# A change to a kernel

A Trainium2 kernel in Tile. Each change is traced through the code before it is run; then its result is given, and at the end why.

## The inputs

From the reference program:

~~~python
kernel_name = 'mk_gnn_ffn_d1_gnn_r8_1ae234'
~~~

The reference program's inputs, by name, type and shape:

~~~text
x: float32 [6250, 512]
src: int32 [100000]
dst: int32 [100000]
edge_attr_8: float32 [100000, 8]
L0_gnn_Wq: float32 [512, 512]
L0_gnn_bq: float32 [512]
L0_gnn_Wk: float32 [512, 512]
L0_gnn_bk: float32 [512]
L0_gnn_Wv: float32 [512, 512]
L0_gnn_bv: float32 [512]
L0_gnn_Wo: float32 [512, 512]
L0_gnn_bo: float32 [512]
L0_ffn_Wa: float32 [3, 160, 160]
L0_ffn_ba: float32 [3, 160]
L0_ffn_Ws: float32 [3, 160, 160]
L0_ffn_bs: float32 [3, 160]
~~~

## The kernel

This version passes the check below. Parts that the changes do not touch are left out, as marked.

~~~python
import math
from contextlib import ExitStack
from functools import partial
import concourse.bass as bass
import concourse.tile as tile
from concourse import mybir
from concourse.ap import dram_disjoint_views
from concourse._compat import with_exitstack
F32 = mybir.dt.float32
I32 = mybir.dt.int32
BF16 = mybir.dt.bfloat16
AF = mybir.ActivationFunctionType
OP = mybir.AluOpType
AX = mybir.AxisListType
ET = mybir.EngineType
PSUM = bass.MemoryType.PSUM
DRAM = bass.MemoryType.DRAM
P = 128
# ... lines 19 to 21 left out
LOB = 17
OFF = 2048
LOM = (1 << LOB) - 1
ROW = 9
GB = 4
# ... lines 27 to 32 left out
CG = 16
@with_exitstack
def gnn_ffn_kernel(
    ctx: ExitStack, tc: tile.TileContext,
    x, src, dst, edge_attr, Wq, bq, Wk, bk, Wv, bv, Wo, bo, Wa, ba, Ws, bs, out,
):
    nc = tc.nc
    N, D = x.shape
    E = src.shape[0]
    H = edge_attr.shape[1]
    DK = D // H
    KC = D // P
    GE = Wa.shape[1]
# ... lines 46 to 68 stand in the diff
    nc.vector.tensor_copy(part, part_i)
    ident = ctile([P, P], "ident")
# ... lines 71 to 82 stand in the diff
    over_i = ctile([1, 1], "over_i", I32)
    def on_all(a, start, n):
        return bass.AP(tensor=a.tensor, offset=a.offset + start, ap=[[0, P], [1, n]])
    def gather(dst_t, table, idx):
        nc.gpsimd.indirect_dma_start(
            out=dst_t, out_offset=None, in_=table,
            in_offset=bass.IndirectOffsetOnAxis(ap=idx, axis=0))
    ow = ctx.enter_context(tc.tile_pool(name="ow", bufs=1))
    wo = ctile([P, KC, D], "wo", pool=ow)
    wq = ctile([P, KC, D], "wq", pool=ow)
    S3 = (0, 32, 64)
    ones3 = ctile([65, P], "ones3", BF16, pool=ow)
    nc.vector.memset(ones3, 1.0)
    bq3 = ctile([65, D], "bq3", BF16, pool=ow)
    bo3 = ctile([66, D], "bo3", BF16, pool=ow)
    some3 = [ctile([P, 66], f"some{i}", pool=ow) for i in range(2)]
    for t in some3:
        nc.vector.memset(t, 0.0)
        for i in S3:
# ... lines 102 to 124 stand in the diff
        nc.vector.tensor_tensor(ov[:, :, 0, :], av[:, :, 0, :], av[:, :, 1, :], op=OP.min)
        nc.vector.tensor_tensor(ov[:, :, 1, :], av[:, :, 0, :], av[:, :, 1, :], op=OP.max)
    def flip_rows(a, o, m):
        av, ov = a.rearrange("p (h m) -> p h m", m=m), o.rearrange("p (h m) -> p h m", m=m)
        h = m // 2
# ... lines 130 to 138 stand in the diff
            nonlocal cur
            for i, (f, l) in enumerate(todo):
                f(v[cur], v[1 - cur], l)
                cur = 1 - cur
                tick(len(todo) - 1 - i)
        def falling(n):
            return [(sort_rows, 1 << j) for j in range(n - 1, -1, -1)]
        nlb = nl.bit_length() - 1
        steps(lv, [st_ for k in range(1, nlb + 1)
                   for st_ in [(flip_rows, 1 << k)] + falling(k - 1)])
        for d in range(1, nh.bit_length()):
            for j0 in range(0, nj, 4):
# ... lines 151 to 202 stand in the diff
        alt_i = ctile([P, 1], "alt_i", I32, pool=sp)
# ... lines 204 to 233 stand in the diff
        def nrows(b):
            return min(P, N - b * P)
# ... lines 236 to 242 stand in the diff
            wkv[nm] = ctile([P, KC, D], "w" + nm, pool=wp)
            nc.sync.dma_start(wkv[nm], w.rearrange("(c p) n -> p c n", p=P))
        bk3 = ctile([65, D], "bk3", BF16, pool=wp)
        def load_row(row):
            t = np2.tile([65, D], F32, tag="row", name="row", bufs=2)
            nc.gpsimd.memset(t, 0.0)
            for i in S3:
                nc.sync.dma_start(t[i:i + 1], row.rearrange("(o n) -> o n", o=1))
# ... lines 251 to 268 stand in the diff
            jk = np2.tile([P, D], F32, tag="jk", name="jk", bufs=1)
            nc.scalar.activation(jk[:r], xts[b][:r], AF.Copy, scale=-1.0 / D,
                                 accum_out=mean[:r, b:b + 1])
# ... lines 272 to 282 stand in the diff
            r = nrows(b)
            xn = np2.tile([P, D], F32, tag="xn", name="xn", bufs=4)
            xt = xts.pop(b)
            nc.sync.dma_start(xx_d[b * P:b * P + r, :D], xt[:r])
            nc.scalar.activation(xn[:r], xt[:r], AF.Identity, bias=shft[:r, b:b + 1],
                                 scale=rstd[:r, b:b + 1])
            nc.sync.dma_start(xx_d[b * P:b * P + r, D:], xn[:r])
            return xn
        def turn(b, xn):
            r = nrows(b)
            pt = nps.tile([P, KC, P], F32, tag="tr", name="tr")
            for c in range(KC):
                nc.tensor.transpose(pt[:, c, :r], xn[:r, c * P:(c + 1) * P], ident[:r, :r])
# ... lines 296 to 310 stand in the diff
                    xnT[b + 1] = turn(b + 1, xn.pop(b + 1))
                    yield
                kvt = np2.tile([P, 2 * D], F32, tag="kvt", name="kvt", bufs=6)
                for i, nm_ in enumerate("kv"):
                    pm = nps.tile([P, D], F32, tag="mm", name="pm", bufs=4)
                    for c in range(KC):
                        nc.tensor.matmul(pm[:r], xnT[b][:, c, :r], wkv[nm_][:, c, :],
                                         start=(c == 0), stop=(i == 1 and c == KC - 1))
                        if c < KC - 1 or i == 0:
                            yield
# ... lines 321 to 344 stand in the diff
        eg = eg_cm.__enter__()
        full = edge_attr[:(P - 1) * CE].rearrange("(p c) h -> p c h", c=CE)
        rec_v = rec_d[1:].rearrange("(p c) k -> p c k", p=P)
        dfull = dst[:(P - 1) * CE].rearrange("(p c) -> p c", c=CE)
        def load_edges(c0):
            c1 = min(c0 + CB, CE)
            bt = eg.tile([P, CB, H], F32, tag="bt", name="bt")
            dt_ = eg.tile([P, CB], I32, tag="dt", name="dt")
# ... lines 353 to 356 left out
            for p0, p1 in PARTS:
                nc.sync.dma_start(bt[p0:p1, :c1 - c0], full[p0:p1, c0:c1])
                nc.sync.dma_start(dt_[p0:p1, :c1 - c0], dfull[p0:p1, c0:c1])
            if last:
                r0 = (P - 1) * CE + c0
# ... lines 362 to 364 left out
                    "(p c) -> p c", p=1))
            return bt, dt_, c0, c1
        def load_step(s, w):
            wn = eg.tile([P, 2, GE], F32, tag="wn", name="wn")
# ... lines 369 to 375 stand in the diff
            if N < NP:
                nc.sync.dma_start(xx_d[N:], zr[:NP - N])
            nc.sync.dma_start(rec_d[0:1, :], zr[0:1, :ROW])
            yield
            chunks = list(range(0, CE, CB))
            cur = load_edges(chunks[0])
            for i in range(6):
                yield
            for i in range(len(chunks)):
                nxt = load_edges(chunks[i + 1]) if i + 1 < len(chunks) else None
                for _ in range(5):
                    yield
                bt, dt_, c0, c1 = cur
                R = eg.tile([P, CB, ROW], F32, tag="R", name="R")
                nc.scalar.copy(R[:, :c1 - c0, 1:], bt[:, :c1 - c0])
                nc.gpsimd.tensor_copy(R.bitcast(I32)[:, :c1 - c0, 0], dt_[:, :c1 - c0])
                nc.sync.dma_start(rec_v[:, c0:c1], R[:, :c1 - c0])
                cur = nxt
# ... lines 394 to 396 left out
            bqt = load_row(bq)
            bor = ctile([1, D], "bor", pool=wp)
            nc.sync.dma_start(bor, bo.rearrange("(o n) -> o n", o=1))
            bv3 = ctile([P, KC, 66], "bv3", pool=wp)
            nc.gpsimd.memset(bv3, 0.0)
            bvc = ctile([P, KC], "bvc", pool=wp)
            with nc.allow_non_contiguous_dma(reason="a small vector"):
                nc.sync.dma_start(bvc, bv.rearrange("(c p) -> p c", p=P))
            one3 = ctile([1, 66], "one3", pool=wp)
# ... lines 406 to 410 left out
            for s, (w, b_) in enumerate(((Wa, ba), (Ws, bs))):
                for p_ in range(2):
                    c = 2 * s + p_
                    cl = slice(c * R2, (c + 1) * R2)
                    with nc.allow_non_contiguous_dma(reason="a few columns of small matrices"):
                        for f0, col in ((0, 0), (2, 35)):
                            fr = slice(4 * p_ + f0, 4 * p_ + f0 + 2)
                            wc = w[0, :, col:col + 2].rearrange("o i -> i o")
                            nc.sync.dma_start(w0[fr, c * P:(c + 1) * P], wc[:, :P])
                            nc.sync.dma_start(
                                w0[fr, NC4 * P + c * R2:NC4 * P + (c + 1) * R2], wc[:, P:])
                        wc = w[2, 100:102, :].rearrange("o i -> i o")
                        nc.sync.dma_start(w2[:, c, 2 * c:2 * c + 2], wc[:P])
                        nc.sync.dma_start(w2[cl, NC4, 2 * c:2 * c + 2], wc[P:])
                        for l, bt in ((0, b0), (1, b1)):
                            bc = b_[l].rearrange("(p n) -> p n", n=1)
                            nc.sync.dma_start(bt[:, c:c + 1], bc[:P])
                            nc.sync.dma_start(bt[cl, NC4:], bc[P:])
                        nc.sync.dma_start(b2[:, c, :], on_all(b_, 2 * GE + 100, 2))
                    yield
            for _ in range(6):
                yield
            pb = nps.tile([P, D], F32, tag="tr", name="pb")
            for c in range(KC):
                nc.tensor.matmul(pb[:66], bv3[:, c, :], wo[:, c, :], start=(c == 0), stop=False)
# ... lines 436 to 442 stand in the diff
                for ic, (i0, ni) in enumerate(((0, P), (P, R2))):
                    nc.tensor.transpose(pt[ic][:ni, :P], wn[:, 0, i0:i0 + ni], ident)
                    nc.tensor.transpose(pt[ic][:ni, P:GE], wn[:R2, 1, i0:i0 + ni], ident[:R2, :R2])
                nc.scalar.copy(w1mm[s], pt[0][:, :P])
                for p_ in range(2):
                    c = 2 * s + p_
                    cl = slice(c * R2, (c + 1) * R2)
                    nc.scalar.copy(w1ml[c][:, cl], pt[0][:, P:GE])
# ... lines 451 to 459 stand in the diff
            count[1] += units
            while count[1] >= 1:
                count[1] -= 1
# ... lines 463 to 556 stand in the diff
            nc.gpsimd.memset(cap[:, bl[0]:bl[-1] + 1], float(c))
        dm_i = ctile([1, NB], "dm_i", I32, pool=sp)
        nc.vector.tensor_scalar(dm_i, pk_i[0:1, :NB], LOB, None, op0=OP.logical_shift_right)
        dm = ctile([1, NB], "dm", pool=sp)
        nc.vector.tensor_scalar(dm, dm_i, -1.0, 63.0, op0=OP.mult, op1=OP.add)
# ... lines 562 to 570 stand in the diff
        over = nc.values_load(over_i[0:1, 0:1], min_val=0, max_val=1,
                              skip_runtime_bounds_check_because="it is the result of a comparison")
    main = dict(reuse_waits="tile")
    ap_ = ctx.enter_context(tc.tile_pool(name="ap", bufs=2, **main))
    kvp = ctx.enter_context(tc.tile_pool(name="kvp", bufs=11, **main))
    o2 = ctx.enter_context(tc.tile_pool(name="o2", bufs=1, **main))
    ops = ctx.enter_context(tc.tile_pool(name="ops", bufs=2, space=PSUM, **main))
    def decode(kg, first, C, f0, t, nbuf, ids=None):
        kgi = kg.bitcast(I32)
        fl = ap_.tile([P, first + C], I32, tag="fl" + t, name="fl", bufs=min(nbuf, 2))
        nc.vector.tensor_scalar(fl, kgi, LOB, None, op0=OP.logical_shift_right)
        if ids is not None:
            nc.vector.tensor_copy(f0, fl[:, 0:1])
            nc.vector.tensor_scalar(ids, fl[:, 0:1], float(-OFF), None, op0=OP.add)
        neg = ap_.tile([P, C], F32, tag="neg" + t, name="neg", bufs=nbuf)
        nc.vector.tensor_scalar(neg, fl[:, first:], f0, NEG, op0=OP.not_equal, op1=OP.mult)
        eid = ap_.tile([P, C], I32, tag="eid" + t, name="eid", bufs=nbuf)
        nc.vector.tensor_scalar(eid, kgi[:, first:], LOM, None, op0=OP.bitwise_and)
        return neg, eid
    turn_ = [0, 0]
    assert CG * H <= P
    pp = ops.tile([P, 2 * P], F32, tag="pp", name="pp", bufs=1)
    def softmax(lg, rec, neg, m0):
        n = lg.shape[1]
        nc.vector.scalar_tensor_tensor(lg, lg, SCALE, rec[:, :, 1:], op0=OP.mult, op1=OP.add)
        nc.vector.tensor_tensor(lg, lg, neg[:, :, None].to_broadcast([P, n, H]), op=OP.add)
# ... lines 597 to 602 left out
        nc.vector.tensor_tensor(lg, lg, m[:, None, :].to_broadcast([P, n, H]), op=OP.subtract)
# ... lines 604 to 607 left out
        nc.scalar.copy(p_ps, lg)
        cor = None
        if m0 is not None:
            cor = ap_.tile([P, H], F32, tag="cor", name="cor", bufs=3)
            nc.vector.tensor_tensor(cor, m0, m, op=OP.subtract)
            nc.scalar.activation(cor, cor, AF.Exp)
        return m, cor, p_ps
    def total(lg, cor, den0):
        den = ap_.tile([P, H], F32, tag="den", name="den", bufs=3)
        nc.vector.tensor_reduce(den, lg.rearrange("p c h -> p h c"), AX.X, OP.add)
        if cor is not None:
            nc.vector.tensor_tensor(den0, den0, cor, op=OP.mult)
            nc.vector.tensor_tensor(den, den, den0, op=OP.add)
        return den
    def heads(t):
# ... lines 623 to 625 left out
        nc.vector.tensor_tensor(y, y, heads(p_y), op=OP.add)
    def divide(y, sums, den, p_y):
        turn_[0] ^= 1
        some = some3[turn_[0]]
# ... lines 630 to 640 left out
    def project(xg, s_):
        pt = ops.tile([P, KC, P], F32, tag="tr", name="tr", bufs=1)
# ... lines 643 to 650 left out
        nc.tensor.matmul(q, ones3, bq3, start=False, stop=True)
# ... lines 652 to 665 left out
    def attend_out(y, some, xg, x1, mv):
        pt = ops.tile([P, KC, P], F32, tag="tr", name="tr", bufs=1)
# ... lines 668 to 679 left out
        nc.tensor.matmul(pm, sT, bo3, start=False, stop=True)
# ... lines 681 to 684 left out
        st = o2.tile([P, 6], F32, tag="st", name="st", bufs=2)
        nc.vector.bn_stats(st, x1)
        nc.vector.bn_aggr(mv, st)
    def alu(x1, mv, n):
# ... lines 689 to 697 left out
        xn = o2.tile([P, GB, P], F32, tag="xn", name="xn")
# ... lines 699 to 709 left out
        nm = o2.tile([P, GB, 4], F32, tag="nm", name="nm")
# ... lines 711 to 722 left out
        pf = ops.tile([P, D], F32, tag="tr", name="pf", bufs=1)
# ... lines 724 to 762 left out
        py = ops.tile([P, D], F32, tag="mm", name="py")[:, :GB * 8].rearrange(
            "p (j s k) -> p j s k", s=2, k=4)
# ... lines 765 to 807 left out
    st = {}
# ... lines 809 to 813 left out
        st[b] = dict(kg=kg)
    def read_keys(b):
        C = CAP[ORDER[b]]
        t, nbuf = ("0", 1) if b == 0 else ("", LA + 3)
        f0 = ap_.tile([P, 1], F32, tag="f0", name="f0")
        neg, eid = decode(st[b]["kg"], 1, C, f0, t, nbuf, ids=nid[:, b:b + 1])
        rec = ap_.tile([P, C, ROW], F32, tag="rec" + t, name="rec", bufs=min(nbuf, LA + 2))
        st[b].update(neg=neg, rec=rec, eid=eid)
# ... lines 822 to 848 left out
    def run(g):
        while alus and g in alus and g is not alus[0]:
            run(alus[0])
        for _ in g:
# ... lines 853 to 856 left out
    def group_end(g, n):
        x1, mv, _ = groups[g]
        for _ in alu(x1, mv, n):
            yield
        for _ in range(4):
# ... lines 862 to 874 left out
    def part_end(b, i, parts, p_y, cor, den):
# ... lines 876 to 890 left out
        some = divide(y, y if i else heads(p_y), den, p_y)
# ... lines 892 to 895 left out
        x1, mv, _ = groups[g]
        for _ in attend_out(y, some, s_["xg"], x1[:, b - g], mv[:, b - g]):
# ... lines 898 to 902 left out
    waiting = []
    def sums(b, i, parts, dot, cor, p_ps, kvs, n_):
# ... lines 905 to 915 left out
        going.append(ends[b])
    with tc.manual_schedule(engines={ET.PE, ET.Activation, ET.DVE, ET.Pool}):
# ... lines 918 to 923 left out
        run(project(st[0]["xg"], st[0]))
        for b in range(NB):
            C = CAP[ORDER[b]]
            s_ = st[b]
# ... lines 928 to 930 left out
            for i in range(parts):
# ... lines 932 to 935 left out
                for s in range(s0, s1, 2):
                    n = min(2, s1 - s)
                    kvt = kvp.tile([P, 2, 2 * D], F32, tag="kv", name="kv")
                    for k in range(n):
                        gather(kvt[:, k, :], kv_d, rec[:, s + k, 0:1].bitcast(I32))
                    kvs.append((kvt, n, s - s0))
# ... lines 942 to 948 left out
                    if s == s0 + 2 and i == 0 and b + 1 < NB:
                        pj = project(st[b + 1]["xg"], st[b + 1])
# ... lines 951 to 960 left out
                waiting.append(partial(sums, b, i, parts, dot, cor, p_ps, kvs, n_))
            if b + 1 < NB:
                run(pj)
        for f in waiting:
# ... lines 965 to 992 stand in the diff
        s_ = {}
        run(project(xg, s_))
        q = s_["q"]
# ... lines 996 to 1001 left out
        rounds = nc.values_load(
            nr_i[0:1, 0:1], min_val=1, max_val=-(-E // CG),
            skip_runtime_bounds_check_because="no node has more edges than there are")
        with tc.For_i(0, rounds, 1):
            nc.vector.tensor_scalar(pc, pc, 1.0, float(NK - CG), op0=OP.add, op1=OP.min)
            kg = ap_.tile([P, CG], F32, tag="kg", name="kgg", bufs=3)
            gather(kg, words, pc)
            nc.vector.tensor_scalar(pc, pc, float(CG - 1), None, op0=OP.add)
            neg, eid = decode(kg, 0, CG, f0, "", LA + 3)
            rec = ap_.tile([P, CG, ROW], F32, tag="rec", name="recg", bufs=LA + 2)
            for s in range(CG):
                gather(rec[:, s, :], rec_d, eid[:, s:s + 1])
            dot = ap_.tile([P, CG, H], F32, tag="dot", name="dotg", bufs=2)
            kvs = []
            for s in range(0, CG, 2):
                kvt = kvp.tile([P, 2, 2 * D], F32, tag="kv", name="kvg")
                for i in range(2):
                    gather(kvt[:, i, :], kv_d, rec[:, s + i, 0:1].bitcast(I32))
                kvs.append((kvt, 2, s))
# ... lines 1021 to 1025 left out
            p_y = ops.tile([P, D], F32, tag="p_y", name="p_yg")
            for kvt, n, s in kvs:
                weigh(kvt, n, dot, p_ps, s, False)
                for j in range(n):
                    nc.tensor.matmul(p_y, ident, kvt[:, j, D:], start=(s + j == 0),
                                     stop=(s + j == CG - 1))
            add_to(y, p_y, cor)
        some = divide(y, y, den, ops.tile([P, D], F32, tag="p_y", name="p_yr"))
        mv = o2.tile([P, GB, 2], F32, tag="mv", name="mv", bufs=2)
        x1 = o2.tile([P, GB, D], F32, tag="x1", name="x1", bufs=2)
        run(attend_out(y, some, xg, x1[:, 0], mv[:, 0]))
# ... lines 1037 to 1045 stand in the diff
    import numpy as _np
    import concourse.bacc as _bacc
    import concourse.tile as _tile
    from concourse import mybir as _mybir
# ... lines 1050 to 1052 left out
    for name in _INS:
        a = _np.ascontiguousarray(inputs[name])
        arrays[f"in_{name}_dram"] = a
        args.append(nc.dram_tensor(f"in_{name}_dram", a.shape, _mybir.dt.from_np(a.dtype), kind="ExternalInput").ap())
    shape = inputs["x"].shape
    args.append(nc.dram_tensor("out_0_dram", shape, _mybir.dt.float32, kind="ExternalOutput").ap())
# ... lines 1059 to 1062 left out
~~~

## The check

Each version is built for the chip and then run in the instruction-level simulator with its race detector on. The run must end, and the outputs must be finite and agree with the reference within bounds. A version can fail by a data race, a semaphore race, a deadlock, NaN or inf, wrong values, a read of memory that it has not written, or a refusal by the build. The simulator fills memory that was never written with NaN and refuses most reads of bytes that still belong to an earlier tile. Tile gives a tile its slot at its first write; tiles of one tag take their slots in the order in which the code first writes them, while other ready work may be reordered; a deadlock over slots is found when the kernel is built.

## Change 1, to the kernel above

~~~diff
--- before.py
+++ after.py
@@ -46,23 +46,26 @@
     assert D == 512 and H == 8 and GE == 160
     NB = -(-N // P)
     NP = NB * P
+    LASTR = N - (NB - 1) * P
     CE = -(-E // P)
     REM = E - (P - 1) * CE
     LO = 1024
     NK = P * LO
+    Q = E + N
+    XR = Q // LO + 1
     assert 0 < REM <= CE and CE + NB <= LO and NB <= 64 and P * CE < LOM and NP + OFF < (1 << 14)
+    assert XR + 16 <= P and 0 < LASTR < P
     assert len(CAP) == NB and sorted(ORDER) == list(range(NB)) and N > (NB - 1) * P
     SCALE = 1.0 / math.sqrt(DK)
     PARTS = ((0, 112), (112, P - 1))
-    LASTR = N - (NB - 1) * P
     const = ctx.enter_context(tc.tile_pool(name="const", bufs=1))
     dram = ctx.enter_context(tc.tile_pool(name="dram", bufs=1, space=DRAM))
     def ctile(shape, name, dt=F32, pool=const):
         return pool.tile(shape, dt, tag=name, name=name)
+    part_i = ctile([P, 1], "part_i", I32)
+    nc.gpsimd.iota(part_i, pattern=[[0, 1]], base=0, channel_multiplier=1)
     iota_i = ctile([P, P], "iota_i", I32)
     nc.gpsimd.iota(iota_i, pattern=[[1, P]], base=0, channel_multiplier=0)
-    part_i = ctile([P, 1], "part_i", I32)
-    nc.gpsimd.iota(part_i, pattern=[[0, 1]], base=0, channel_multiplier=1)
     iota = ctile([P, P], "iota")
     nc.vector.tensor_copy(iota, iota_i)
     part = ctile([P, 1], "part")
@@ -71,12 +74,12 @@
     nc.vector.tensor_scalar(ident, iota, part, None, op0=OP.is_equal)
     eps = ctile([P, 1], "eps")
     nc.vector.memset(eps, EPS)
+    warm = ctile([P, 1], "warm")
+    nc.scalar.activation(warm, eps, AF.Sqrt)
     kv_d = ctile([N, 2 * D], "kv_d", pool=dram)
     xx_d = ctile([NP, 2 * D], "xx_d", pool=dram)
     rec_d = ctile([P * CE + 1, ROW], "rec_d", pool=dram)
     sorted_d = ctile([NK], "sorted_d", pool=dram)
-    deg_d = ctile([NP], "deg_d", I32, pool=dram)
-    pos_d = ctile([64 * P], "pos_d", I32, pool=dram)
     words = sorted_d.rearrange("(m n) -> m n", n=1)
     pos_i = ctile([P, 64], "pos_i", I32)
     nid = ctile([P, NB], "nid", I32)
@@ -102,23 +105,7 @@
             nc.vector.memset(t[:, i + 1:i + 2], 1.0)
     R2 = GE - P
     NC4 = 4
-    def zeros(shape, name):
-        t = ctile(shape, name, pool=ow)
-        nc.gpsimd.memset(t, 0.0)
-        return t
-    w0 = zeros([8, (NC4 + 1) * P], "w0")
-    w2 = zeros([P, NC4 + 1, 2 * NC4], "w2")
-    b0 = ctile([P, NC4 + 1], "b0", pool=ow)
-    b1 = ctile([P, NC4 + 1], "b1", pool=ow)
-    b2 = ctile([P, NC4, 2], "b2", pool=ow)
-    w1mm = [ctile([P, P], f"w1mm{s}", pool=ow) for s in range(2)]
-    w1ml = [zeros([P, P], f"w1ml{c}") for c in range(NC4)]
-    w1lm = [zeros([P, P], f"w1lm{c}") for c in range(NC4)]
-    w1ll = zeros([P, P], "w1ll")
-    wgt_i = ctile([P, 4, 16], "wgt_i", I32, pool=ow)
-    nc.gpsimd.iota(wgt_i, pattern=[[0, 4], [-1, 16]], base=16, channel_multiplier=0)
     wgt = ctile([P, 4 * 16], "wgt", pool=ow)
-    nc.vector.tensor_copy(wgt, wgt_i.rearrange("p g k -> p (g k)"))
     def sort_rows(a, o, l):
         pat = "p (h w l) -> p h w l"
         av, ov = a.rearrange(pat, w=2, l=l), o.rearrange(pat, w=2, l=l)
@@ -130,9 +117,9 @@
         nc.vector.tensor_tensor(ov[:, :, :h], av[:, :, :h], av[:, :, m - 1:h - 1:-1], op=OP.min)
         nc.vector.tensor_tensor(ov[:, :, h:], av[:, :, h:], av[:, :, h - 1::-1], op=OP.max)
     def sort_all(bufs, nh, nl, sgn, alt, psum, tick):
-        nj = max(nl // P, 1)
+        nj, w = max(nl // P, 1), min(nl, P)
         lv = [b[:nh, :nl] for b in bufs]
-        hv = [b[:, :nj * nh] for b in bufs]
+        hv = [b[:w, :nj * nh] for b in bufs]
         nc.vector.tensor_scalar(lv[1], lv[0], alt[:nh], None, op0=OP.mult)
         cur = 1
         def steps(v, todo):
@@ -151,52 +138,55 @@
                 j1 = min(j0 + 4, nj)
                 pt = psum.tile([P, 4 * P], F32, tag="st", name="st")
                 for j in range(j0, j1):
-                    nc.tensor.transpose(pt[:, (j - j0) * nh:(j - j0 + 1) * nh],
-                                        lv[cur][:, j * P:(j + 1) * P], ident[:nh, :nh])
+                    nc.tensor.transpose(pt[:w, (j - j0) * nh:(j - j0 + 1) * nh],
+                                        lv[cur][:, j * w:(j + 1) * w], ident[:nh, :nh])
                 nc.vector.tensor_tensor(
                     hv[1 - cur][:, j0 * nh:j1 * nh].rearrange("p (j h) -> p j h", h=nh),
-                    pt[:, :(j1 - j0) * nh].rearrange("p (j h) -> p j h", h=nh),
-                    sgn[:, d - 1, None, :nh].to_broadcast([P, j1 - j0, nh]), op=OP.mult)
+                    pt[:w, :(j1 - j0) * nh].rearrange("p (j h) -> p j h", h=nh),
+                    sgn[:w, d - 1, None, :nh].to_broadcast([w, j1 - j0, nh]), op=OP.mult)
             cur = 1 - cur
             steps(hv, falling(d))
             for j0 in range(0, nj, 4):
                 j1 = min(j0 + 4, nj)
                 pt = psum.tile([P, 4 * P], F32, tag="st", name="st")
                 for j in range(j0, j1):
-                    nc.tensor.transpose(pt[:nh, (j - j0) * P:(j - j0 + 1) * P],
-                                        hv[cur][:, j * nh:(j + 1) * nh], ident)
-                nc.vector.tensor_copy(lv[1 - cur][:, j0 * P:j1 * P], pt[:nh, :(j1 - j0) * P])
+                    nc.tensor.transpose(pt[:nh, (j - j0) * w:(j - j0 + 1) * w],
+                                        hv[cur][:, j * nh:(j + 1) * nh], ident[:w, :w])
+                nc.vector.tensor_copy(lv[1 - cur][:, j0 * w:j1 * w], pt[:nh, :(j1 - j0) * w])
             cur = 1 - cur
             steps(lv, falling(nlb))
-        return lv[cur]
+        return lv[cur], lv[1 - cur]
     with tc.tile_pool(name="sort", bufs=1, side="right") as sp, \
             tc.tile_pool(name="node", bufs=1, side="right") as wp, \
             tc.tile_pool(name="node2", bufs=2, side="right") as np2, \
             tc.tile_pool(name="sps", bufs=2, space=PSUM) as sps, \
             tc.tile_pool(name="nps", bufs=2, space=PSUM) as nps, \
-            ExitStack() as ctx2, \
             tc.manual_schedule(engines={ET.PE, ET.Activation, ET.DVE, ET.Pool, ET.SP}):
         key = [ctile([P, LO], f"key{i}", pool=sp) for i in range(2)]
         ki = key[0].bitcast(I32)
-        src_i = ctile([P, LO], "src_i", I32, pool=sp)
+        src_i = ctile([P, CE], "src_i", I32, pool=sp)
         sfull = src[:(P - 1) * CE].rearrange("(p c) -> p c", c=CE)
         for p0, p1 in PARTS:
-            nc.sync.dma_start(src_i[p0:p1, :CE], sfull[p0:p1])
-        nc.sync.dma_start(src_i[P - 1:, :CE], src[E - CE:].rearrange("(p c) -> p c", p=1))
-        nc.gpsimd.iota(src_i[:, CE:CE + NB], pattern=[[P, NB]], base=0, channel_multiplier=1)
-        nc.gpsimd.memset(src_i[:, CE + NB:], NP)
+            nc.sync.dma_start(src_i[p0:p1], sfull[p0:p1])
+        nc.sync.dma_start(src_i[P - 1:], src[E - CE:].rearrange("(p c) -> p c", p=1))
         num_i = ctile([P, CE], "num_i", I32, pool=sp)
         nc.gpsimd.iota(num_i, pattern=[[1, CE]], base=1, channel_multiplier=CE)
         col_i = ctile([P, CE], "col_i", I32, pool=sp)
         nc.gpsimd.iota(col_i, pattern=[[1, CE]], base=0, channel_multiplier=0)
+        nc.gpsimd.iota(ki[:, CE:CE + NB], pattern=[[P, NB]], base=OFF, channel_multiplier=1)
+        nc.gpsimd.memset(ki[:, CE + NB:], ((NP + OFF) << LOB) + 1)
         twice = ctile([P, 1], "twice", pool=sp)
         nc.vector.tensor_scalar(twice, part, float(P - 1), float(CE - REM), op0=OP.is_equal,
                                 op1=OP.mult)
         nc.vector.tensor_scalar(num_i, num_i, twice, None, op0=OP.subtract)
         nc.vector.tensor_scalar(col_i, col_i, twice, float(NP + OFF), op0=OP.is_lt, op1=OP.mult)
-        nc.vector.tensor_scalar(ki[:, CE:], src_i[:, CE:], float(OFF), None, op0=OP.add)
-        nc.vector.tensor_scalar(ki[:, CE:], ki[:, CE:], LOB, None, op0=OP.logical_shift_left)
-        nc.vector.scalar_tensor_tensor(ki[:, :CE], src_i[:, :CE], float(OFF), col_i,
+        none = ctile([P, 1], "none", I32, pool=sp)
+        nc.vector.tensor_scalar(none, part, float(LASTR), None, op0=OP.is_ge)
+        nc.vector.tensor_scalar(ki[:, CE:CE + NB], ki[:, CE:CE + NB], LOB, None,
+                                op0=OP.logical_shift_left)
+        nc.vector.tensor_tensor(ki[:, CE + NB - 1:CE + NB], ki[:, CE + NB - 1:CE + NB], none,
+                                op=OP.bitwise_or)
+        nc.vector.scalar_tensor_tensor(ki[:, :CE], src_i, float(OFF), col_i,
                                        op0=OP.add, op1=OP.max)
         nc.vector.tensor_scalar(ki[:, :CE], ki[:, :CE], LOB, None, op0=OP.logical_shift_left)
         nc.vector.tensor_tensor(ki[:, :CE], ki[:, :CE], num_i, op=OP.bitwise_or)
@@ -204,30 +194,42 @@
         nc.vector.tensor_scalar(alt_i, part_i, 1, None, op0=OP.bitwise_and)
         alt = ctile([P, 1], "alt", pool=sp)
         nc.vector.tensor_scalar(alt, alt_i, -2.0, 1.0, op0=OP.mult, op1=OP.add)
-        gray = ctile([P, P], "gray", I32, pool=sp)
-        nc.vector.tensor_scalar(gray, iota_i, 1, None, op0=OP.logical_shift_right)
-        nc.vector.tensor_tensor(gray, gray, iota_i, op=OP.bitwise_xor)
         sgn = ctile([P, 7, P], "sgn", pool=sp)
-        bit = ctile([P, 7, P], "bit", I32, pool=sp)
-        for d in range(7):
-            nc.vector.tensor_scalar(bit[:, d], gray, d, 1, op0=OP.logical_shift_right,
-                                    op1=OP.bitwise_and)
-        nc.vector.tensor_scalar(sgn, bit, -2.0, 1.0, op0=OP.mult, op1=OP.add)
+        nc.gpsimd.memset(sgn, 1.0)
+        for d in range(6):
+            nc.gpsimd.memset(sgn[:, d].rearrange("p (h w l) -> p h w l", w=4, l=1 << d)[:, :, 1:3],
+                             -1.0)
+        nc.gpsimd.memset(sgn[:, 6, P // 2:], -1.0)
+        down = ctile([P, LO], "down", I32, pool=sp)
+        nc.gpsimd.iota(down, pattern=[[-1, LO]], base=LO, channel_multiplier=0)
         SG = 7
-        NG = -(-NB // SG)
-        RUN = 512
-        NR = LO // RUN
-        nn_i = ctile([P, NB], "nn_i", I32, pool=sp)
-        nc.gpsimd.iota(nn_i, pattern=[[P, NB]], base=OFF, channel_multiplier=1)
-        skey = ctile([P, NB], "skey", I32, pool=sp)
-        begin_i = ctile([P, NG], "begin_i", I32, pool=sp)
-        nc.gpsimd.iota(begin_i, pattern=[[SG * P, NG]], base=OFF, channel_multiplier=0)
-        begin = ctile([P, NG], "begin", pool=sp)
-        nc.gpsimd.tensor_copy(begin, begin_i)
-        one_b = ctile([P, 1], "one_b", BF16, pool=sp)
-        nc.gpsimd.memset(one_b, 1.0)
+        SEG, ROWN = 64, 72
+        first = ctile([P, LO // SEG * 8], "first", pool=sp)
+        first2 = ctile([P, LO // SEG * 8], "first2", pool=sp)
+        seen_n = ctile([P, ROWN + 1], "seen_n", pool=sp)
+        nc.gpsimd.memset(seen_n, 0.0)
+        over_r = ctile([P, P], "over_r", pool=sp)
+        nc.gpsimd.memset(over_r, 0.0)
+        onef = ctile([P, 1], "onef", pool=sp)
+        nc.gpsimd.memset(onef, 1.0)
+        wgt_i = ctile([P, 4, 16], "wgt_i", I32, pool=sp)
+        nc.gpsimd.iota(wgt_i, pattern=[[0, 4], [-1, 16]], base=16, channel_multiplier=0)
+        nc.gpsimd.tensor_copy(wgt, wgt_i.rearrange("p g k -> p (g k)"))
+        def zeros(shape, name):
+            t = ctile(shape, name, pool=ow)
+            nc.gpsimd.memset(t, 0.0)
+            return t
+        w0 = zeros([8, (NC4 + 1) * P], "w0")
+        w2 = zeros([P, NC4 + 1, 2 * NC4], "w2")
+        b0 = ctile([P, NC4 + 1], "b0", pool=ow)
+        b1 = ctile([P, NC4 + 1], "b1", pool=ow)
+        b2 = ctile([P, NC4, 2], "b2", pool=ow)
+        w1mm = [ctile([P, P], f"w1mm{s}", pool=ow) for s in range(2)]
+        w1ml = [zeros([P, P], f"w1ml{c}") for c in range(NC4)]
+        w1lm = [zeros([P, P], f"w1lm{c}") for c in range(NC4)]
+        w1ll = zeros([P, P], "w1ll")
         xts = {}
-        mean, rstd, shft = [ctile([P, NG * SG], nm, pool=wp) for nm in ("mean", "rstd", "shft")]
+        mean, rstd, shft = [ctile([P, NB], nm, pool=wp) for nm in ("mean", "rstd", "shft")]
         if NB * P > N:
             nc.gpsimd.memset(rstd, 1.0)
             nc.gpsimd.memset(mean, 0.0)
@@ -236,7 +238,7 @@
         def load_x(b):
             xts[b] = np2.tile([P, D], F32, tag="xt", name="xt", bufs=3 * SG)
             nc.sync.dma_start(xts[b][:nrows(b)], x[b * P:b * P + nrows(b)])
-        for b in range(SG):
+        for b in range(2):
             load_x(b)
         wkv = {}
         for nm, w in (("k", Wk), ("v", Wv)):
@@ -251,18 +253,21 @@
             return t
         def split(o, t, n):
             m = S3[2] + n
-            nc.vector.memset(o, 0.0)
+            nc.gpsimd.memset(o, 0.0)
             h = np2.tile([66, D], BF16, tag="half", name="half", bufs=2)
-            nc.vector.tensor_copy(h[:m], t)
-            nc.vector.tensor_copy(o[0:n], h[0:n])
-            nc.vector.tensor_tensor(t, t, h[:m], op=OP.subtract)
+            nc.gpsimd.tensor_copy(h[:m], t)
+            nc.gpsimd.tensor_copy(o[0:n], h[0:n])
+            nc.gpsimd.tensor_tensor(t, t, h[:m], op=OP.subtract)
             h = np2.tile([66, D], BF16, tag="half", name="half", bufs=2)
-            nc.vector.tensor_copy(h[:m], t)
-            nc.vector.tensor_copy(o[32:32 + n], h[32:32 + n])
-            nc.vector.tensor_tensor(t, t, h[:m], op=OP.subtract)
-            nc.vector.tensor_copy(o[64:64 + n], t[64:64 + n])
-        split(bk3, load_row(bk), 1)
-        for b in range(SG, 2 * SG):
+            nc.gpsimd.tensor_copy(h[:m], t)
+            nc.gpsimd.tensor_copy(o[32:32 + n], h[32:32 + n])
+            nc.gpsimd.tensor_tensor(t, t, h[:m], op=OP.subtract)
+            nc.gpsimd.tensor_copy(o[64:64 + n], t[64:64 + n])
+        bkt = load_row(bk)
+        for b in range(2, SG):
+            load_x(b)
+        split(bk3, bkt, 1)
+        for b in range(SG, 11):
             load_x(b)
         def stats(b):
             r = nrows(b)
@@ -272,11 +277,12 @@
             jk = np2.tile([P, D], F32, tag="jk", name="jk", bufs=1)
             nc.scalar.activation(jk[:r], xts[b][:r], AF.Square, bias=mean[:r, b:b + 1], scale=1.0,
                                  accum_out=rstd[:r, b:b + 1])
+        GRP = [0, 2, 5, 9] + list(range(14, NB, SG)) + [NB]
         def group_sd(g):
-            g0, g1 = g * SG, min(g * SG + SG, NB)
+            g0, g1 = GRP[g], GRP[g + 1]
             nc.scalar.activation(rstd[:, g0:g1], rstd[:, g0:g1], AF.Sqrt, bias=eps, scale=1.0 / D)
         def group_rstd(g):
-            g0, g1 = g * SG, min(g * SG + SG, NB)
+            g0, g1 = GRP[g], GRP[g + 1]
             nc.vector.reciprocal(rstd[:, g0:g1], rstd[:, g0:g1])
             nc.vector.tensor_tensor(shft[:, g0:g1], mean[:, g0:g1], rstd[:, g0:g1], op=OP.mult)
         def norm(b):
@@ -296,15 +302,24 @@
             xnT = np2.tile([P, KC, P], F32, tag="xnT", name="xnT", bufs=3)
             nc.scalar.copy(xnT[:, :, :r], pt[:, :, :r])
             return xnT
+        begun = [0, 11]
+        def stats_upto(n):
+            while begun[0] < min(n, NB):
+                stats(begun[0])
+                begun[0] += 1
+                if begun[0] in GRP:
+                    group_sd(GRP.index(begun[0]) - 1)
+                if begun[1] < NB:
+                    load_x(begun[1])
+                    begun[1] += 1
         def node_work():
             xn, xnT = {}, {}
             group_rstd(0)
-            for b in range(3):
+            for b in range(2):
                 xn[b] = norm(b)
             xnT[0] = turn(0, xn.pop(0))
+            stats_upto(5)
             yield
-            seen = SG
-            loaded = 2 * SG
             for b in range(NB):
                 r = nrows(b)
                 if b + 1 < NB:
@@ -321,24 +336,14 @@
                     if i == 0:
                         nc.tensor.matmul(pm[:r], ones3[:, :r], bk3, start=False, stop=True)
                         yield
+                        if b + 2 < NB:
+                            if b + 2 in GRP:
+                                group_rstd(GRP.index(b + 2))
+                            xn[b + 2] = norm(b + 2)
                     nc.scalar.copy(kvt[:r, i * D:(i + 1) * D], pm[:r])
                 nc.sync.dma_start(kv_d[b * P:b * P + r], kvt[:r])
                 del xnT[b]
-                if b + 3 < NB:
-                    xn[b + 3] = norm(b + 3)
-                for _ in range(3 if seen < b + 2 * SG else 1):
-                    if seen < NB:
-                        stats(seen)
-                        if seen % SG == SG - 1 or seen == NB - 1:
-                            group_sd(seen // SG)
-                        seen += 1
-                        if loaded < NB:
-                            load_x(loaded)
-                            loaded += 1
-                if b == 3:
-                    group_rstd(1)
-                elif (b + 6) % SG == 0 and 2 <= (b + 6) // SG < NG:
-                    group_rstd((b + 6) // SG)
+                stats_upto(min(8 + 3 * b, b + 12))
                 yield
         CB = 196
         eg_cm = tc.tile_pool(name="edge", bufs=2, side="right")
@@ -369,7 +374,6 @@
             nc.sync.dma_start(wn[:, 0, :], w[1, :P, :])
             nc.sync.dma_start(wn[:R2, 1, :], w[1, P:, :])
             return wn
-        rows = []
         def other_work():
             zr = ctile([P, 2 * D], "zr", pool=wp)
             nc.gpsimd.memset(zr, 0.0)
@@ -436,7 +440,8 @@
             nc.tensor.matmul(pb[:66], one3, bor, start=False, stop=True)
             bot = ctile([66, D], "bot", pool=wp)
             nc.scalar.copy(bot, pb[:66])
-            rows.extend([(bq3, bqt, 1), (bo3, bot, 2)])
+            split(bq3, bqt, 1)
+            split(bo3, bot, 2)
             yield
             for s, wn in enumerate(wns):
                 pt = [nps.tile([P, D], F32, tag="tr", name="ptw") for _ in range(2)]
@@ -451,9 +456,7 @@
                     nc.scalar.copy(w1lm[c][cl, :], pt[1][:R2, :P])
                     nc.scalar.copy(w1ll[cl, cl], pt[1][:R2, P:GE])
                 yield
-        for b in range(SG):
-            stats(b)
-        group_sd(0)
+        stats_upto(2)
         nodes, others = node_work(), other_work()
         count = [0, 0.0]
         def work(units):
@@ -463,94 +466,76 @@
                 next(nodes, None)
         def tick(left):
             count[0] += 1
-            if count[0] > 12 and left > 1:
+            if count[0] > 1 and left > 1:
                 work(2.2 if left < 11 else 1.7)
             if count[0] % 3 == 0:
                 next(others, None)
-        nc.vector.tensor_scalar(skey, nn_i, LOB, None, op0=OP.logical_shift_left)
-        srt = sort_all(key, P, LO, sgn, alt, sps, tick)
+        turn_up = ctile([P, P], "turn_up", pool=sp)
+        nxt = ctile([P, 1], "nxt", pool=sp)
+        base = ctile([P, 1], "base", pool=sp)
+        both = ctile([P, P // 2], "both", pool=sp)
+        def tables():
+            lastr = (Q - 1) // LO
+            nc.gpsimd.tensor_scalar(turn_up, iota, part, -1.0, op0=OP.subtract, op1=OP.is_equal)
+            nc.gpsimd.tensor_scalar(nxt, part, float(lastr), float(LO * (lastr + 1) - Q + LO),
+                                    op0=OP.is_equal, op1=OP.mult)
+            nc.gpsimd.tensor_scalar(nxt, nxt, float(-LO), None, op0=OP.add)
+            nc.gpsimd.tensor_scalar(base, part, float(LO), float(LO - Q), op0=OP.mult, op1=OP.add)
+            nc.gpsimd.tensor_tensor(both, ident[:, :P // 2], ident[:, P // 2:], op=OP.add)
+        tables()
+        srt, spare = sort_all(key, P, LO, sgn, alt, sps, tick)
         nc.sync.dma_start(sorted_d.rearrange("(p c) -> p c", c=LO), srt)
         for _ in others:
             pass
         eg_cm.__exit__(None, None, None)
-        gp = ctx2.enter_context(tc.tile_pool(name="gr", bufs=10, side="right"))
-        cols = gp.tile([P, SG * P], I32, tag="cols", name="cols", bufs=1)
-        nc.gpsimd.iota(cols, pattern=[[1, SG * P]], base=0, channel_multiplier=0)
-        h_i = ctile([P, NR], "h_i", I32, pool=sp)
-        nc.vector.tensor_scalar(h_i, srt.bitcast(I32)[:, ::RUN], LOB, None,
-                                op0=OP.logical_shift_right)
-        h_f = ctile([P, NR], "h_f", pool=sp)
-        nc.vector.tensor_copy(h_f, h_i)
-        heads_ = ctile([P, NG, NR], "heads", pool=sp)
-        nc.vector.tensor_tensor(heads_, h_f[:, None, :].to_broadcast([P, NG, NR]),
-                                begin[:, :, None].to_broadcast([P, NG, NR]), op=OP.subtract)
-        rowf = ctile([P, NB], "rowf", pool=sp)
-        row_i = ctile([P, NB], "row_i", I32, pool=sp)
-        cnt = ctile([P, NB], "cnt", pool=sp)
-        pF = sps.tile([P, 4 * P], F32, tag="st", name="pF")
-        runs = sorted_d.rearrange("(p c) -> p c", c=RUN)
-        def find(g):
-            n = min(SG, NB - g * SG)
-            cmp = gp.tile([P, NR, SG * P], BF16, tag="cmp", name="cmp", bufs=2)
-            for k in range(NR):
-                nc.vector.tensor_scalar(cmp[:, k, :n * P], cols[:, :n * P], heads_[:, g, k:k + 1],
-                                        None, op0=OP.is_gt)
-            for j in range(n):
-                for k in range(NR):
-                    nc.tensor.matmul(pF[:, g * SG + j:g * SG + j + 1], cmp[:, k, j * P:(j + 1) * P],
-                                     one_b, start=(k == 0), stop=(k == NR - 1))
-        def count_runs(n):
-            for b, gr in grs[:n]:
-                nc.vector.tensor_scalar(gr, gr, skey.bitcast(F32)[:, b:b + 1], None, op0=OP.is_lt,
-                                        op1=OP.add, accum_out=cnt[:, b:b + 1])
-                work(1.5)
-            del grs[:n]
-        def fetch_runs(g):
-            b0_, b1_ = g * SG, min(g * SG + SG, NB)
-            nc.vector.tensor_scalar(rowf[:, b0_:b1_], pF[:, b0_:b1_], -1.0, 0.0, op0=OP.add,
-                                    op1=OP.max)
-            nc.vector.tensor_copy(row_i[:, b0_:b1_], rowf[:, b0_:b1_])
-            for b in range(b0_, b1_):
-                gr = gp.tile([P, RUN], F32, tag="gr", name="gr")
-                gather(gr, runs, row_i[:, b:b + 1])
-                grs.append((b, gr))
-        grs = []
-        for g in range(NG):
-            find(g)
-            fetch_runs(g)
-            if g:
-                count_runs(SG)
-        count_runs(NB)
-        Pn = ctile([P, 64], "Pn", pool=sp)
-        nc.gpsimd.memset(Pn, float(E + NP))
-        nc.vector.scalar_tensor_tensor(Pn[:, :NB], rowf, float(RUN), cnt, op0=OP.mult, op1=OP.add)
-        pP = sps.tile([P, 4 * P], F32, tag="st", name="pP")
-        nc.tensor.transpose(pP[:64, :P], Pn, ident)
-        nc.tensor.transpose(pP[:NB, P:P + 1], Pn[0:1, 1:NB + 1], ident[0:1, 0:1])
-        PT = ctile([64, P + 1], "PT", pool=sp)
-        nc.vector.tensor_copy(PT[:, :P], pP[:64, :P])
-        nc.vector.tensor_copy(PT[:NB, P:], pP[:NB, P:P + 1])
-        dgT = ctile([64, P], "dgT", pool=sp)
-        nc.vector.tensor_tensor(dgT[:NB], PT[:NB, 1:], PT[:NB, :P], op=OP.subtract)
-        nc.vector.tensor_scalar(dgT[:NB], dgT[:NB], -1.0, None, op0=OP.add)
-        dgT_i = ctile([64, P], "dgT_i", I32, pool=sp)
-        nc.vector.tensor_copy(dgT_i[:NB], dgT[:NB])
-        nc.sync.dma_start(deg_d.rearrange("(b p) -> b p", p=P), dgT_i[:NB])
+        low = spare.bitcast(I32)
+        nc.vector.tensor_scalar(low, srt.bitcast(I32), LOM, None, op0=OP.bitwise_and)
+        nc.vector.scalar_tensor_tensor(spare, low, 0.0, down, op0=OP.is_equal, op1=OP.mult)
+        work(5)
+        for i in range(LO // SEG):
+            nc.vector.max(first[:, 8 * i:8 * i + 8], spare[:, SEG * i:SEG * i + SEG])
+        a, o = first, first2
+        for i in range(ROWN // 8):
+            t8 = seen_n[:, 8 * i:8 * i + 8]
+            nc.vector.max(t8, a)
+            if i == 0:
+                pN = sps.tile([P, 4 * P], F32, tag="st", name="pN")
+                nc.tensor.matmul(pN[:, 0:1], turn_up, seen_n[:, 0:1], start=True, stop=True)
+                work(3)
+            if i < ROWN // 8 - 1:
+                nc.vector.match_replace(o, t8, a, 0.0)
+                a, o = o, a
+        nx = ctile([P, 1], "nx", pool=sp)
+        nc.vector.tensor_tensor(nx, pN[:, 0:1], nxt, op=OP.add)
+        here, then = seen_n[:, :ROWN], seen_n[:, 1:]
+        isn = ctile([P, ROWN], "isn", pool=sp)
+        found = ctile([P, 1], "found", pool=sp)
+        nc.vector.tensor_scalar(isn, here, 0.0, None, op0=OP.is_gt, op1=OP.add, accum_out=found)
+        to_nx = ctile([P, ROWN], "to_nx", pool=sp)
+        nc.vector.tensor_scalar(to_nx, then, 0.0, nx, op0=OP.is_equal, op1=OP.mult)
+        dk = ctile([P, ROWN], "dk", pool=sp)
+        nc.vector.tensor_tensor(dk, here, then, op=OP.subtract)
+        nc.vector.tensor_tensor(dk, dk, to_nx, op=OP.subtract)
+        nc.vector.tensor_scalar(dk, dk, 64.0, float(-(LOM + 1)), op0=OP.min, op1=OP.mult)
+        nc.vector.tensor_tensor(dk, dk, here, op=OP.subtract)
+        nc.vector.scalar_tensor_tensor(dk, dk, base, isn, op0=OP.add, op1=OP.mult)
+        for h in range(2):
+            rw = slice(64 * h, 64 * h + 64)
+            nc.vector.tensor_copy(over_r[rw, XR + 8 * h:XR + 8 * h + 8], dk[rw, 64:])
+        pE = sps.tile([P, 4 * P], F32, tag="st", name="pE")
+        nc.tensor.matmul(pE[:, :64], over_r, both, start=True, stop=True)
         k2 = [ctile([P, P], f"k2{i}", pool=sp) for i in range(2)]
-        nc.vector.memset(k2[0], float(64 * (LOM + 1)))
-        nc.vector.tensor_scalar(dgT[:NB], dgT[:NB], 63.0, -1.0, op0=OP.min, op1=OP.mult)
-        nc.vector.tensor_scalar(dgT[:NB], dgT[:NB], 63.0, float(LOM + 1), op0=OP.add, op1=OP.mult)
-        nc.vector.tensor_tensor(k2[0][:NB], dgT[:NB], PT[:NB, :P], op=OP.add)
-        srt2 = sort_all(k2, 64, P, sgn, alt, sps, lambda left: work(0.4))
+        nc.vector.tensor_tensor(k2[0][:, :64], dk[:, :64], pE[:, :64], op=OP.min)
+        srt2, _ = sort_all(k2, P, 64, sgn, alt, sps, lambda left: work(0.5 if left > 1 else 0))
         pT = sps.tile([P, 4 * P], F32, tag="st", name="pT")
-        nc.tensor.transpose(pT[:, :64], srt2, ident[:64, :64])
+        nc.tensor.transpose(pT[:64, :P], srt2, ident)
+        nc.tensor.matmul(pT[0:1, P:P + 1], found, onef, start=True, stop=True)
+        pk = ctile([P, 64], "pk", pool=sp)
+        for h in range(2):
+            nc.scalar.copy(pk[64 * h:64 * h + 64], pT[:64, h:P:2])
         pk_i = ctile([P, 64], "pk_i", I32, pool=sp)
-        nc.vector.tensor_copy(pk_i, pT[:, :64])
+        nc.vector.tensor_scalar(pk_i, pk, float(64 * (LOM + 1) + Q), None, op0=OP.add)
         nc.vector.tensor_scalar(pos_i, pk_i, LOM, None, op0=OP.bitwise_and)
-        pr_i = ctile([64, P], "pr_i", I32, pool=sp)
-        nc.vector.tensor_copy(pr_i, srt2)
-        nc.vector.tensor_scalar(pr_i, pr_i, LOM, None, op0=OP.bitwise_and)
-        nc.sync.dma_start(pos_d.rearrange("(b p) -> b p", p=P), pr_i)
         cap = ctile([1, NB], "cap", pool=sp)
         for c in sorted(set(CAP)):
             bl = [b for b in range(NB) if CAP[b] == c]
@@ -562,9 +547,9 @@
         ov = ctile([1, 1], "ov", pool=sp)
         nc.vector.tensor_tensor(dm, dm, cap, op=OP.is_gt)
         nc.vector.tensor_reduce(ov, dm, AX.X, OP.max)
+        nc.vector.tensor_scalar(dm[:, 0:1], pT[0:1, P:P + 1], float(N), None, op0=OP.not_equal)
+        nc.vector.tensor_tensor(ov, ov, dm[:, 0:1], op=OP.max)
         nc.vector.tensor_copy(over_i, ov)
-        for r in rows:
-            split(*r)
         for _ in nodes:
             pass
     with nc.allow_non_contiguous_dma(reason="columns of a small table"):
@@ -965,28 +950,50 @@
             f()
         while going or alus:
             pump()
-    def general(b, rows):
+    RUN = 512
+    NR = LO // RUN
+    def where(nf, tag):
+        sk = o2.tile([P, 1], I32, tag="g_sk", name="sk")
+        nc.vector.tensor_scalar(sk, nf, float(OFF), None, op0=OP.add)
+        nc.vector.tensor_scalar(sk, sk, LOB, None, op0=OP.logical_shift_left)
+        n0 = o2.tile([P, 1], F32, tag="g_n0", name="n0")
+        nc.vector.tensor_tensor(n0, nf, part, op=OP.subtract)
+        hd = o2.tile([P, NR], F32, tag="g_hd", name="hd")
+        nc.vector.tensor_scalar(hd, g_h, n0, None, op0=OP.subtract)
+        pw = ops.tile([P, D], F32, tag="tr", name="pw", bufs=1)
+        for k in range(NR):
+            cmp = o2.tile([P, P], F32, tag="g_c", name="cmp")
+            nc.vector.tensor_scalar(cmp, iota, hd[:, k:k + 1], None, op0=OP.is_gt)
+            nc.tensor.matmul(pw[:, 0:1], cmp, g_one, start=(k == 0), stop=(k == NR - 1))
+        row = o2.tile([P, 1], F32, tag="g_rw", name="row")
+        nc.vector.tensor_scalar(row, pw[:, 0:1], -1.0, 0.0, op0=OP.add, op1=OP.max)
+        row_i = o2.tile([P, 1], I32, tag="g_ri", name="row_i")
+        nc.vector.tensor_copy(row_i, row)
+        gr = kvp.tile([P, 2, 2 * D], F32, tag="kv", name="gr")[:, 0, :RUN]
+        gather(gr, sorted_d.rearrange("(p c) -> p c", c=RUN), row_i)
+        pos = o2.tile([P, 1], F32, tag=tag, name="pos")
+        nc.vector.tensor_scalar(gr, gr, sk.bitcast(F32), None, op0=OP.is_lt, op1=OP.add,
+                                accum_out=pos)
+        nc.vector.scalar_tensor_tensor(pos, row, float(RUN), pos, op0=OP.mult, op1=OP.add)
+        return pos
+    def general(rows):
+        pos = where(g_n, "g_p0")
+        nc.vector.tensor_scalar(g_n, g_n, 1.0, None, op0=OP.add)
+        dg_f = where(g_n, "g_p1")
+        nc.vector.tensor_tensor(dg_f, dg_f, pos, op=OP.subtract)
         pc = o2.tile([P, 1], I32, tag="g_pc", name="pc")
-        with nc.allow_non_contiguous_dma(reason="a column of a small table"):
-            nc.sync.dma_start(pc, pos_d.rearrange("(b p) -> p b", p=P)[:, b])
-        k0 = o2.tile([P, 1], F32, tag="g_k0", name="k0")
-        gather(k0, words, pc)
-        f_i = o2.tile([P, 1], I32, tag="g_f", name="f_i")
-        nc.vector.tensor_scalar(f_i, k0.bitcast(I32), LOB, None, op0=OP.logical_shift_right)
+        nc.vector.tensor_copy(pc, pos)
         f0 = o2.tile([P, 1], F32, tag="g_f0", name="f0")
-        nc.vector.tensor_copy(f0, f_i)
+        nc.vector.tensor_scalar(f0, g_n, float(OFF - 1), None, op0=OP.add)
         ids = o2.tile([P, 1], I32, tag="g_id", name="ids")
-        nc.vector.tensor_scalar(ids, f_i, float(-OFF), None, op0=OP.add)
-        dg_i = o2.tile([P, 1], I32, tag="g_dg", name="dg_i")
-        gather(dg_i, deg_d.rearrange("(m n) -> m n", n=1), ids)
-        dg_f = o2.tile([P, 1], F32, tag="g_df", name="dg_f")
-        nc.vector.tensor_copy(dg_f, dg_i)
+        nc.vector.tensor_scalar(ids, g_n, -1.0, None, op0=OP.add)
+        nc.vector.tensor_scalar(g_n, g_n, float(P - 1), None, op0=OP.add)
         pt = ops.tile([P, D], F32, tag="tr", name="ptg", bufs=1)
         nc.tensor.transpose(pt[0:1, :P], dg_f, ident)
         nr = o2.tile([1, 1], F32, tag="g_nr", name="nr")
         nc.vector.tensor_reduce(nr, pt[0:1, :P], AX.X, OP.max)
         nr_i = o2.tile([1, 1], I32, tag="g_ni", name="nr_i")
-        nc.vector.tensor_scalar(nr_i, nr, 1.0, float(CG - 1), op0=OP.max, op1=OP.add)
+        nc.vector.tensor_scalar(nr_i, nr, 2.0, float(CG - 2), op0=OP.max, op1=OP.add)
         nc.vector.tensor_scalar(nr_i, nr_i, CG.bit_length() - 1, None, op0=OP.logical_shift_right)
         xg = ap_.tile([P, 2 * D], F32, tag="xg", name="xgg", bufs=4)
         gather(xg, xx_d, ids)
@@ -1037,9 +1044,20 @@
         run(alu(x1, mv, 1))
         scatter(out, x1[:, 0], ids, rows)
     with tc.If(over > 0):
-        with tc.For_i(0, NB - 1, 1) as b:
-            general(bass.ds(b, 1), P)
-        general(slice(NB - 1, NB), LASTR)
+        g_h = o2.tile([P, NR], F32, tag="g_h", name="g_h")
+        g_k = o2.tile([P, NR], F32, tag="g_k", name="g_k")
+        with nc.allow_non_contiguous_dma(reason="one key of each run"):
+            nc.sync.dma_start(g_k, sorted_d.rearrange("(p k c) -> p k c", p=P, k=NR)[:, :, 0])
+        g_i = o2.tile([P, NR], I32, tag="g_i", name="g_i")
+        nc.vector.tensor_scalar(g_i, g_k.bitcast(I32), LOB, None, op0=OP.logical_shift_right)
+        nc.vector.tensor_scalar(g_h, g_i, float(-OFF), None, op0=OP.add)
+        g_one = o2.tile([P, 1], F32, tag="g_one", name="g_one")
+        nc.vector.memset(g_one, 1.0)
+        g_n = o2.tile([P, 1], F32, tag="g_n", name="g_n")
+        nc.vector.tensor_copy(g_n, part)
+        with tc.For_i(0, NB - 1, 1):
+            general(P)
+        general(LASTR)
 _INS = ['x', 'src', 'dst', 'edge_attr_8', 'L0_gnn_Wq', 'L0_gnn_bq', 'L0_gnn_Wk', 'L0_gnn_bk', 'L0_gnn_Wv',
         'L0_gnn_bv', 'L0_gnn_Wo', 'L0_gnn_bo', 'L0_ffn_Wa', 'L0_ffn_ba', 'L0_ffn_Ws', 'L0_ffn_bs']
 def kernel(**inputs):
~~~

### Trace

1. Hunks in order.
 - Asserts and `Q = E + N`, `XR` appear; `LASTR` moves up; `part_i` swaps with `iota_i`.
 - A `warm` Sqrt is added; DRAM tables `deg_d` and `pos_d` go.
 - `zeros`, `w0`, `w1ml` and `wgt_i` move into the sort scope.
 - `sort_all` takes width `w` and returns both buffers.
 - Keys: `src_i` shrinks to CE columns; node and pad columns go straight into `ki`; pad nodes get low bit 1.
 - `sgn` becomes memsets; `down`, `first`, `first2`, `seen_n`, `over_r` and `onef` are new.
 - `split` moves to Pool; node work is regrouped by `GRP` and `begun`.
 - The position search (pool `gr`, `find`, `Pn`) becomes `max`/`match_replace` plus small matmuls in PSUM tag `st`.
 - `general` finds positions by `where`.

2. Sign table. The old value was bit d of `i ^ (i>>1)`, which is bit d xor bit d+1. In groups of 4·2^d, quarters 1 and 2 give 1, which is `[:, :, 1:3]` at -1. For d = 5, l = 32 and h = 1. For d = 6 bit 7 is 0, so the upper half is -1, as `sgn[:, 6, P // 2:]` writes. The tables agree.

3. Keys. The iota gives OFF + 128·b + p, then the shift by 17 follows. `none` is 1 where p >= LASTR and is or-ed into column NB-1 only, so nodes N..NP-1 have low bits 1 and real nodes 0. Edges have low bits `num_i` >= 1. Every column below CE, from CE to CE+NB, and beyond is written before the sort. The pad constant `((NP + OFF) << LOB) + 1` needs more than 24 bits. Would a memset into an int32 tile keep the +1? The Trainium skill warns that Vector scalar immediates are fp32, but does not say how a GpSimd integer memset encodes its constant. If the bit were lost, `found` would differ from N and `over_i` would be set; this remains a residual risk.

4. `sort_all` for k2: nh = 128, nl = 64, so nj = 1, w = 64. `lv` is [128,64] and `hv` is [64,128]. The forward transpose writes `pt[:64, 0:128]` with `ident[:128,:128]`; the multiply writes all of `hv`; the return uses `ident[:64,:64]` and writes `lv[:, 0:64]`. Columns 64..127 of `k2` are never initialised by the caller, but `hv` is fully written before `steps(hv, ...)` reads it. For keys w = 128 gives the old code.

5. Marker search. `low` masks the sorted keys into the idle buffer; the sort result itself is only read, by this mask and by the DMA to `sorted_d`, so there is no overlap. `spare` becomes LO - col at markers and 0 elsewhere. Sixteen segments of 64 each give 8 maxima, filling `first` [P,128]. Nine trips fill `seen_n[:, 0:72]`; trip i = 8 skips the replace; column 72 stays 0 from the memset. Each row is descending, hence in position order. More than 8 markers in a segment or 72 in a row would lose some, which lowers `found`, and `op0=OP.not_equal` with N raises the fallback flag.

6. Gaps. `turn_up[p,j]` is 1 when j - p = -1, so `pN[j]` is `seen_n[j+1,0]`, and 0 at j = 127. For the last marker of a row, gap = here - (s - LO), the distance into the next row. In row `lastr`, `nxt` is LO(lastr+1) - Q, giving the distance to Q. An inner marker uses here - then. An empty following row gives at least LO, capped at 64.

7. Packing. `base - here` = p·1024 + col - Q. So `dk` = -gap·2^17 + pos - Q, at most about 2^23 + Q in size and below 2^24, thus exact in fp32. Adding `64 * (LOM + 1) + Q` yields (64-gap)·2^17 + pos. Since gap = deg + 1, `63 - high` is deg, capped at 63 as before. Empty entries are 0 and become high 64, pos Q, sorting last.

8. Overflow columns. `over_r[64h+j, XR+8h+k]` holds `dk[64h+j, 64+k]`; the product with `both` puts it in row XR+8h+k, column j. Rows from XR hold no markers because lastr <= XR-1, and XR + 16 <= P is asserted. The min with 0 selects the negative extra, and elsewhere `pE` is 0. All of `over_r` was zeroed earlier. Only one tensor input of that min is in PSUM.

9. Order of slots. `pk[64h+c, b]` = `pT[c, 2b+h]`, element (2b+h)·64 + c = 128b + 64h + c. That matches the block layout. The `found` matmul with start clears written-bits only, and the transposed data in the bank stay. ScalarE reads partitions 0–63 and writes at 64, a legal quadrant start. Empty slots point at position Q, whose key is pad node N; `xx_d[N:]` is zeroed, and Q plus a window stays inside NK by the assert on XR. Low bits 1 select record row 1, which exists.

10. Node work. `GRP` starts 0, 2, 5, 9, 14, 21. Before the loop, statistics reach 5. At b = 0, `b + 2` = 2 calls `group_rstd(1)` for 2..4, ready. At b = 3, group 5..8 needs 9; the end of b = 2 reached 14. At b = 19, 21..27 needs 28; the end of b = 18 reached 30. The final group closes at NB. Tiles `xt`: after iteration b, loads reach b+22 and norms b+2, so 20 are live of 21 slots. No slot cycle arises on SP.

11. `xn[b+1]` is popped at iteration b after being made at b-1, or by the first loop for b = 0. `split` on Pool has bkt loaded before it; the row memset precedes its DMA. Two `half` tiles meet bufs 2. Starts 32 and 64 are legal. `bqt` and `bot` are complete before their splits, and the main part uses `bq3` and `bo3` afterwards.

12. PSUM and space. `pN`, `pE` and `pT` use the two `st` slots in turn, with all readers of an older one issued before its successor's reuse. The large `gr` pool disappears; `sp` gains `down` (4 KiB) and a few KiB while losing `bit` and `gray`. A total cannot be formed.

13. Fallback. `where` counts run heads below the node, gathers 512 keys and counts smaller ones. `dg_f` = deg + 1; (dg+14) >> 4 with floor 2 gives at least one round. `g_n` gains 1 then 127, so 128 per trip, starting from `part`. `g_k` covers runs p·NR + k. `f0` = n + OFF and `ids` = n. Everything is written before it is read. No remaining printed line names `pos_d`, `deg_d`, `ctx2` or the old list `rows`.

14. Weighing. No fault appears. The riskiest new access is the gather at empty slots' position Q, closed by `assert XR + 16 <= P and 0 < LASTR < P` and the zeroed `xx_d[N:]`. The remaining doubts are the integer memset constant and unseen space. A pass is forecast.

Verdict before the run: it passes the check (chance of passing: 77 in 100).

### Result

The version passed the check.

## Why change 1 passed

A near version deadlocked:

~~~text
DeadlockException: Deadlock detected!
Tile xt_551 (needed by I-552, InstDMACopy from kernel.py::240) is waiting for a slot of tag 'xt' (without tag= or offset=, a tile's tag is its name) of pool 'node2' (bufs=21); all of that tag's slots are held by xt_221, xt_233, xt_235, xt_237, xt_239, xt_241, xt_250, xt_257, xt_294, xt_300, xt_307, xt_365, xt_371, xt_377, xt_422, xt_428, xt_434, xt_478, xt_484, xt_491, xt_545.
Tile xn_766 (needed by I-768, InstActivation from kernel.py::293) is waiting for a slot of tag 'xn' (without tag= or offset=, a tile's tag is its name) of pool 'node2' (bufs=4); all of that tag's slots are held by xn_581, xn_625, xn_673, xn_725.
[cut]
~~~

From that version to this one:

~~~diff
--- before.py
+++ after.py
@@ -268,5 +268,5 @@
             load_x(b)
         split(bk3, bkt, 1)
-        for b in range(SG, 12):
+        for b in range(SG, 11):
             load_x(b)
         def stats(b):
@@ -303,5 +303,5 @@
             nc.scalar.copy(xnT[:, :, :r], pt[:, :, :r])
             return xnT
-        begun = [0, 12]
+        begun = [0, 11]
         def stats_upto(n):
             while begun[0] < min(n, NB):
@@ -344,5 +344,5 @@
                 nc.sync.dma_start(kv_d[b * P:b * P + r], kvt[:r])
                 del xnT[b]
-                stats_upto(min(8 + 3 * b, b + 14))
+                stats_upto(min(8 + 3 * b, b + 12))
                 yield
         CB = 196
~~~

The easiest place to break is the prefetch depth of tag `xt`, `bufs=3 * SG`, 21 slots. In this version loads number 11 plus the statistics. After `stats_upto(min(8 + 3 * b, b + 12))` that is at most b + 23 tiles, while `norm(b + 2)` has popped b + 3. So at most 20 are live (b = 2: 25 loaded, 5 popped).

The near version starts at 12 and allows `b + 14`: b + 26 loaded, 23 live. At b = 2 it holds 26 - 5 = 21. At b = 3 `norm(5)` frees one, load 26 takes it, and load 27 finds none. The message fits. Counting by the order of the ids, the holders are likely tiles 6 to 26, and `xt_551` tile 27.

The slot needed is tile 6, released only after `norm(6)` and its `nc.sync.dma_start(xx_d[b * P:b * P + r, :D], xt[:r])`. That store comes later on the same SP queue, which `manual_schedule` lists as `ET.SP`, so it likely sits behind the load. The `xn` stores wait there too, so four `xn` slots fill and `xn_766` also waits.

The rule comes from the code's counts and the message.

On a chip. No chip run of this version is shown, and a pass in the simulator leaves that open.

The trace in hindsight. The forecast was right. Step 10 decided it: "20 are live of 21 slots" recounts as (b + 23) - (b + 3). It did not spell out that a 22nd load would stand ahead of the freeing store on SP, but its count is the one that separates the two versions. Step 3's doubt about the integer memset is likely settled by the run: the main part runs whatever `over_i` is, and with the bit lost the pad keys would count as markers and bring node NP, past the last row of `xx_d`, into its gathers. Step 12's unseen space total is settled, since the build succeeded. Step 13 rests partly on lines left out of `general`, and nothing shows whether that path ran.

To carry over. When a change alters how far loads run ahead under a manual order, count at each loop trip the tiles loaded minus the tiles whose last reader is already issued. The count must stay within `bufs`, because a load waiting for a slot on the queue that also carries the freeing store cannot be passed.
